# A change to a kernel

A Trainium2 kernel in Tile for eight cores. Each change is traced through the code before it is run; then its result is given, and at the end why.

## The kernel

This version passes the check below.

~~~python
from concourse import mybir
import concourse.bass as bass
from concourse.kernels.custom_comms.operand import get_peer_info
from concourse.libnrt import ArmIdentity, PhysicalAddress, TRN2_NUM_CORES_PER_NODE, logical_to_physical_core_id
ACT = mybir.ActivationFunctionType
ALU = mybir.AluOpType
ET = mybir.EngineType
BF = mybir.dt.bfloat16
F32 = mybir.dt.float32
F32R = mybir.dt.float32r
U32 = mybir.dt.uint32
def input_shard_spec():
    return {
        "L0_attn_x": (("core_a", "core_b"), "hbm", None),
        "L0_c": (("core_a", "core_b"), None),
    }
def bass_arm(k):
    return ArmIdentity(k, n=TRN2_NUM_CORES_PER_NODE)
def root_of(arm):
    return PhysicalAddress.from_phys(logical_to_physical_core_id(arm.logical - arm.logical % 8, arm.node_id_4), node_id=arm.node_id_4)
def kernel(tc, ins, outs):
    nc = tc.nc
    out = outs[0][:, :, :].rearrange("b n c -> (b n) c")
    x_in = ins["L0_attn_x"][0]
    GROUPS = [list(range(8))]
    pid = nc.vector.partition_id()
    pb = nc.vector.snap((pid // 2) * 2, min_val=0, max_val=6)
    with (
        tc.sbuf_pool(name="wp", bufs=1) as wp,
        tc.sbuf_pool(name="act", bufs=1) as ap,
        tc.psum_pool(name="ps", bufs=1) as ps,
        tc.manual_schedule(engines={ET.PE}),
    ):
        def mm(shape=(128, 512), dt=F32):
            return ps.tile(list(shape), dt, name="mm", tag="mm", bufs=4)
        def tp(shape, dt):
            return ps.tile(list(shape), dt, name="tp", tag="tp", bufs=2)
        def sm(shape):
            return ps.tile(list(shape), F32, name="sm", tag="sm", bufs=2)
        x = ap.tile([128, 4, 512], BF, name="x", tag="x")
        nc.sync.dma_start(out=x[:], in_=x_in.rearrange("(t p) c -> p t c", p=128))
        cc = ap.tile([128, 4], BF, name="cc")
        nc.scalar.dma_start(out=cc[:], in_=ins["L0_c"][0].rearrange("(k p) -> p k", p=128), allow_slow_non_contiguous=True)
        wq_n = ap.tile([128, 12, 512], BF, name="wq_n", tag="t24")
        wmod = ap.tile([128, 4, 3072], BF, name="wmod", tag="wmod")
        wpj_n = ap.tile([128, 4, 512], BF, name="wpj_n", tag="wpj_n")
        wq_v = ins["L0_attn_w_qkv"][:, :].rearrange("(o p) c -> p o c", p=128)
        wmod_v = ins["L0_wmod"][:, :].rearrange("(k p) n -> p k n", p=128)
        nc.sync.dma_start(out=wq_n[:, 4:8], in_=wq_v[:, 4:8])
        nc.scalar.dma_start(out=wmod[:, :, 0:1024], in_=wmod_v[:, :, 0:1024])
        nc.sync.dma_start(out=wq_n[:, 8:12], in_=wq_v[:, 8:12])
        nc.scalar.dma_start(out=wq_n[:, 0:4], in_=wq_v[:, 0:4])
        nc.sync.dma_start(out=wpj_n[:], in_=ins["L0_attn_w_proj"][:, :].rearrange("(o p) c -> p o c", p=128))
        bp1 = ap.tile([1, 512], BF, name="bp1")
        nc.scalar.dma_start(out=bp1[:], in_=ins["L0_attn_b_proj"][:].rearrange("(o c) -> o c", o=1))
        nc.sync.dma_start(out=wmod[:, :, 1024:1536], in_=wmod_v[:, :, 1024:1536])
        rbB = ap.tile([128, 8], BF, name="rbB")
        nc.scalar.dma_start(out=rbB[:], in_=ins["L0_ffn_router_bias"][:].partition_broadcast(128))
        gw_n = ap.tile([8, 512], BF, name="gw_n")
        nc.scalar.dma_start(out=gw_n[:], in_=ins["L0_ffn_gate_w"][:, :])
        nc.sync.dma_start(out=wmod[:, :, 1536:3072], in_=wmod_v[:, :, 1536:3072])
        sw2_n = ap.tile([128, 4, 704], BF, name="sw2_n", tag="hs")
        nc.scalar.dma_start(out=sw2_n[:], in_=ins["L0_ffn_sw2"][:, :].rearrange("(o p) c -> p o c", p=128))
        idf = wp.tile([128, 128], F32, name="idf")
        nc.gpsimd.memset(idf[:], 0.0)
        nc.gpsimd.affine_select(out=idf[:], in_=idf[:], compare_op=ALU.not_equal, fill=1.0, base=0,
                                pattern=[[-1, 128]], channel_multiplier=1)
        idb = wp.tile([128, 128], BF, name="idb")
        nc.gpsimd.tensor_copy(idb[:], idf[:])
        iota8 = wp.tile([128, 8], F32, name="iota8")
        nc.gpsimd.iota(iota8[:], pattern=[[1, 8]], base=0, channel_multiplier=0, allow_small_or_imprecise_dtypes=True)
        oneb = wp.tile([128, 128], BF, name="oneb")
        nc.gpsimd.memset(oneb[:], 1.0)
        ltri = wp.tile([128, 128], BF, name="ltri")
        nc.gpsimd.affine_select(out=ltri[:], in_=oneb[:], compare_op=ALU.is_gt, fill=0.0, base=0,
                                pattern=[[1, 128]], channel_multiplier=-1)
        one8 = wp.tile([128, 8], F32, name="one8")
        nc.gpsimd.memset(one8[:], 1.0)
        mhalf = wp.tile([128, 1], F32, name="mhalf")
        nc.gpsimd.memset(mhalf[:], -0.5)
        self_f = ap.tile([48, 4, 4, 32], F32, name="self_f", tag="w2k", bufs=2)
        nc.gpsimd.memset(self_f[:], 0.0)
        for b0 in (0, 32):
            nc.gpsimd.affine_select(out=self_f[:], in_=self_f[:], compare_op=ALU.not_equal, fill=1.0, base=-b0,
                                    pattern=[[-4, 4], [-1, 4], [0, 32]], channel_multiplier=1)
        selr = wp.tile([48, 4, 128], F32R, name="selr")
        nc.vector.tensor_copy(selr[:], self_f[:].rearrange("r c h i -> r c (h i)"))
        warm = ap.tile([128, 1], F32, name="warm")
        nc.scalar.activation(warm[:], mhalf[:], ACT.Silu)
        cs = ap.tile([128, 4], F32, name="cs")
        nc.scalar.activation(cs[:], cc[:], ACT.Silu)
        chl = ap.tile([128, 4, 2], BF, name="chl")
        nc.vector.tensor_copy(chl[:, :, 0], cs[:])
        nc.vector.tensor_tensor(chl[:, :, 1], cs[:], chl[:, :, 0], ALU.subtract)
        crep = ap.tile([128, 4, 2, 128], BF, name="crep", tag="c2k")
        nc.vector.tensor_copy(crep[:], chl[:].unsqueeze(3).to_broadcast([128, 4, 2, 128]))
        def ln_stats(src, name):
            st = ap.tile([128, 4, 6], F32, name=name + "st")
            mv = ap.tile([128, 4, 2], F32, name=name + "mv")
            rs = ap.tile([128, 4], F32, name=name + "rs")
            nm = ap.tile([128, 4], F32, name=name + "nm")
            return st, mv, rs, nm
        def ln_tile(src, dst, bufs, t):
            st, mv, rs, nm = bufs
            nc.vector.bn_stats(st[:, t, :], src)
            nc.vector.bn_aggr(mv[:, t, :], st[:, t, :])
            nc.vector.tensor_scalar_add(mv[:, t, 1:2], mv[:, t, 1:2], 1e-5)
            nc.gpsimd.tensor_tensor(rs[:, t:t + 1], mv[:, t, 1:2], mhalf[:], ALU.pow)
            nc.vector.scalar_tensor_tensor(nm[:, t:t + 1], mv[:, t, 0:1], -1.0, rs[:, t:t + 1], ALU.mult, ALU.mult)
            nc.scalar.activation(dst[:, t, :], src, ACT.Identity, bias=nm[:, t:t + 1], scale=rs[:, t:t + 1])
        z1 = ap.tile([128, 4, 512], F32, name="z1", tag="z")
        b1 = ln_stats(x, "l1")
        st1, mv1, rs1, nm1 = b1
        for t in range(4):
            nc.vector.bn_stats(st1[:, t, :], x[:, t, :])
            nc.vector.bn_aggr(mv1[:, t, :], st1[:, t, :])
        nc.vector.tensor_scalar_add(mv1[:, :, 1], mv1[:, :, 1], 1e-5)
        nc.gpsimd.tensor_tensor(rs1[:], mv1[:, :, 1], mhalf[:].to_broadcast([128, 4]), ALU.pow)
        nc.vector.scalar_tensor_tensor(nm1[:], mv1[:, :, 0], -1.0, rs1[:], ALU.mult, ALU.mult)
        for t in range(4):
            if t % 2:
                nc.vector.tensor_scalar(z1[:, t, :], x[:, t, :], rs1[:, t:t + 1], nm1[:, t:t + 1], ALU.mult, ALU.add)
            else:
                nc.scalar.activation(z1[:, t, :], x[:, t, :], ACT.Identity, bias=nm1[:, t:t + 1], scale=rs1[:, t:t + 1])
        wqT = ap.tile([128, 4, 1536], F32R, name="wqT", tag="wqT")
        flip = [0]
        def evac(dst, src):
            flip[0] ^= 1
            if flip[0]:
                nc.vector.tensor_copy(dst, src)
            else:
                nc.scalar.copy(dst, src)
        def trans_w(nat, nblk, dst, tail=None):
            sizes = [128] * nblk
            if tail:
                sizes[-1] = tail
            for k in range(4):
                for b0 in range(0, nblk, 8):
                    bl = list(range(b0, min(b0 + 8, nblk)))
                    pt = tp([128, 1024], BF)
                    n = 0
                    for b in bl:
                        s = sizes[b]
                        nc.tensor.transpose(pt[:, n:n + s], nat[0:s, b, k * 128:(k + 1) * 128], idb[0:s, 0:s])
                        n += s
                    evac(dst[:, k, b0 * 128:b0 * 128 + n], pt[:, 0:n])
        def trans_q(j):
            for k in range(4):
                pt = tp([128, 512], BF)
                for o in range(4):
                    nc.tensor.transpose(pt[:, o * 128:(o + 1) * 128], wq_n[:, 4 * j + o, k * 128:(k + 1) * 128], idb[:])
                evac(wqT[:, k, j * 512:(j + 1) * 512], pt[:])
        trans_q(1)
        modc = ap.tile([128, 5, 4], F32, name="modc")
        pms = ap.tile([128, 5, 4, 2], F32, name="pms")
        def mods(lo, hi):
            pm = sm([128, 5, 4, 2])
            for i in range(lo, hi):
                j = (0, 1, 3, 4, 5)[i]
                for m in range(4):
                    for k in range(4):
                        nc.tensor.matmul(pm[:, i, m, :], wmod[:, k, j * 512 + m * 128:j * 512 + (m + 1) * 128],
                                         chl[:, k, :], start=k == 0, stop=k == 3)
            nc.vector.tensor_copy(pms[:, lo:hi], pm[:, lo:hi])
            nc.vector.tensor_tensor(modc[:, lo:hi], pms[:, lo:hi, :, 0], pms[:, lo:hi, :, 1], ALU.add)
            for i in (1, 3):
                if lo <= i < hi:
                    nc.vector.tensor_scalar_add(modc[:, i, :], modc[:, i, :], 1.0)
        mods(0, 2)
        hT = ap.tile([128, 4, 512], F32R, name="hT", tag="tC")
        for k in range(4):
            pt = tp([128, 512], F32)
            for t in range(4):
                nc.tensor.transpose(pt[:, t * 128:(t + 1) * 128], z1[:, t, k * 128:(k + 1) * 128], idf[:])
            if k % 2:
                nc.vector.tensor_scalar(hT[:, k, :], pt[:], modc[:, 1, k:k + 1], modc[:, 0, k:k + 1], ALU.mult, ALU.add)
            else:
                nc.scalar.activation(hT[:, k, :], pt[:], ACT.Identity, bias=modc[:, 0, k:k + 1], scale=modc[:, 1, k:k + 1])
        trans_q(2)
        ks = ap.tile([128, 4, 512], F32R, name="ks", tag="tA")
        vs = ap.tile([128, 4, 512], F32R, name="vs", tag="tB")
        for t in range(4):
            pk = mm()
            for k in range(4):
                nc.tensor.matmul(pk[:], hT[:, k, t * 128:(t + 1) * 128], wqT[:, k, 512:1024], start=k == 0, stop=k == 3)
            nc.vector.tensor_relu(ks[:, t, :], pk[:])
            pv = mm()
            for k in range(4):
                nc.tensor.matmul(pv[:], hT[:, k, t * 128:(t + 1) * 128], wqT[:, k, 1024:1536], start=k == 0, stop=k == 3)
            nc.scalar.copy(vs[:, t, :], pv[:])
        onesr = ap.tile([128, 128], F32R, name="onesr")
        nc.vector.tensor_copy(onesr[:], oneb[:])
        pay = ap.tile([128, 4, 34], F32, name="pay")
        pvk = mm()
        pks = sm([128, 4, 2])
        for c in range(4):
            cs_ = slice(c * 128, (c + 1) * 128)
            for t in range(4):
                nc.tensor.matmul(pvk[:, cs_], vs[:, t, cs_], ks[:, t, cs_], start=t == 0, stop=t == 3)
            for t in range(4):
                nc.tensor.matmul(pks[:, c, :], ks[:, t, cs_], onesr[:, 0:2], start=t == 0, stop=t == 3)
        pvk4 = pvk[:].rearrange("p (c q) -> p c q", c=4)
        for h in range(4):
            r = slice(32 * h, 32 * h + 32)
            nc.vector.tensor_copy(pay[r, :, 0:32], pvk4[r, :, r])
        nc.vector.tensor_copy(pay[:, :, 32:34], pks[:])
        every = ap.tile([128, 8, 136], F32, name="every", tag="every")
        with tc.collective(replica_groups=GROUPS, shared_outs=[every[:]], sems=1) as cl:
            (rs_,) = cl.sems
            inc = cl.remote_dma_broadcast_einops(every[:], pay[:].rearrange("p c f -> p (c f)"), remote_sem=rs_, repeat="R p f -> S p R f")
            cl.wait_inc(rs_, inc, acquire=[every[:]])
        trans_q(0)
        qT = ap.tile([128, 4, 512], F32R, name="qT", tag="tD")
        for o in range(4):
            pq = mm()
            for k in range(4):
                nc.tensor.matmul(pq[:], wqT[:, k, o * 128:(o + 1) * 128], hT[:, k, :], start=k == 0, stop=k == 3)
            nc.scalar.activation(qT[:, o, :], pq[:], ACT.Relu)
        wpT = ap.tile([128, 4, 512], F32R, name="wpT", tag="z")
        trans_w(wpj_n, 4, wpT)
        gsB = {}
        for nme, j in (("ga", 2),):
            pg = mm()
            n = 0
            for k in range(4):
                for s in range(2):
                    nc.tensor.matmul(pg[:], crep[:, k, s, :], wmod[:, k, j * 512:(j + 1) * 512], start=n == 0, stop=n == 7)
                    n += 1
            mag = ap.tile([128, 512], F32, name="mag", tag="w2k", bufs=2)
            sg = ap.tile([128, 512], F32, name="sg", tag="w2k", bufs=2)
            gg = wp.tile([128, 512], F32, name=nme)
            nc.vector.tensor_scalar(mag[:], pg[:], -1.0, 0.25, ALU.mult, ALU.max)
            nc.vector.tensor_tensor(mag[:], pg[:], mag[:], ALU.max)
            nc.vector.tensor_scalar(sg[:], pg[:], 0.0, 2.0, ALU.is_ge, ALU.mult)
            nc.vector.scalar_tensor_tensor(gg[:], sg[:], 1.0, mag[:], ALU.subtract, ALU.mult)
            gsB[nme] = gg
        x2 = ap.tile([128, 4, 512], F32, name="x2", tag="tC")
        gab = ap.tile([1, 512], F32R, name="gab", tag="w2k", bufs=2)
        nc.gpsimd.tensor_tensor(gab[:], gsB["ga"][0:1, :], bp1[:], ALU.mult)
        mods(2, 5)
        gbc = wp.tile([128, 4], F32, name="gbc")
        gbt = ap.tile([128, 2, 4], F32, name="gbt")
        nc.vector.tensor_scalar(gbt[:, 0, :], modc[:, 4, :], -1.0, 0.25, ALU.mult, ALU.max)
        nc.vector.tensor_tensor(gbt[:, 0, :], modc[:, 4, :], gbt[:, 0, :], ALU.max)
        nc.vector.tensor_scalar(gbt[:, 1, :], modc[:, 4, :], 0.0, 2.0, ALU.is_ge, ALU.mult)
        nc.vector.scalar_tensor_tensor(gbc[:], gbt[:, 1, :], 1.0, gbt[:, 0, :], ALU.subtract, ALU.mult)
        gT = wp.tile([128, 4, 8], BF, name="gT")
        pgt = tp([128, 32], BF)
        for k in range(4):
            nc.tensor.transpose(pgt[:, k * 8:(k + 1) * 8], gw_n[:, k * 128:(k + 1) * 128], idb[0:8, 0:8])
        nc.vector.tensor_copy(gT[:], pgt[:].rearrange("p (k e) -> p k e", k=4))
        s13 = ap.tile([128, 2, 4, 704], BF, name="s13", tag="s13")
        s1T, s3T = s13[:, 0], s13[:, 1]
        swn = ap.tile([128, 12, 512], BF, name="swn", tag="t24")
        for i, nme in enumerate(("sw1", "sw3")):
            src = ins["L0_ffn_" + nme]
            nc.sync.dma_start(out=swn[:, 6 * i:6 * i + 5, :], in_=src[0:640, :].rearrange("(o p) c -> p o c", p=128))
            nc.sync.dma_start(out=swn[0:64, 6 * i + 5, :], in_=src[640:704, :])
        for o in range(4):
            nc.gpsimd.tensor_scalar(sw2_n[:, o, :], sw2_n[:, o, :], gbc[:, o:o + 1], None, ALU.mult)
        s2T = wp.tile([128, 6, 512], BF, name="s2T")
        def sw_group(g, cp):
            pt = ps.tile([128, 704], BF, name="sm", tag="sm", bufs=2)
            if g < 8:
                for b in range(6):
                    n = 128 if b < 5 else 64
                    nc.tensor.transpose(pt[:, b * 128:b * 128 + n], swn[0:n, 6 * (g // 4) + b, (g % 4) * 128:(g % 4 + 1) * 128], idb[0:n, 0:n])
                cp(s13[:, g // 4, g % 4, :], pt[:])
            else:
                f = g - 8
                w = 128 if f < 5 else 64
                for o in range(4):
                    nc.tensor.transpose(pt[0:w, o * 128:(o + 1) * 128], sw2_n[:, o, f * 128:f * 128 + w], idb[:])
                cp(s2T[0:w, f, :], pt[0:w, 0:512])
        W1f = ap.tile([128, 8 * 1408 + 32], BF, name="W1f", tag="wmod")
        W1 = W1f[:, 0:8 * 1408].rearrange("p (e k h) -> p e k h", e=8, k=4)
        nc.gpsimd.memset(W1f[:, 8 * 1408:], 0.0)
        W3f = wp.tile([128, 8 * 1408 + 32], BF, name="W3f")
        W3 = W3f[:, 0:8 * 1408].rearrange("p (e k h) -> p e k h", e=8, k=4)
        nc.gpsimd.memset(W3f[:, 8 * 1408:], 0.0)
        W2 = ap.tile([128, 8, 3, 512], BF, name="W2", tag="wqT")
        nc.gpsimd.memset(W2[96:128, :, 2, :], 0.0)
        for e in range(8):
            nc.sync.dma_start(out=W1[:, e], in_=ins["L0_ffn_W1"][e].rearrange("(k p) h -> p k h", p=128))
            nc.scalar.dma_start(out=W3[:, e], in_=ins["L0_ffn_W3"][e].rearrange("(k p) h -> p k h", p=128))
            nc.sync.dma_start(out=W2[:, e, 0:2, :], in_=ins["L0_ffn_W2"][e, 0:256, :].rearrange("(k p) h -> p k h", p=128))
            nc.scalar.dma_start(out=W2[0:96, e, 2, :], in_=ins["L0_ffn_W2"][e, 256:352, :])
        BDf = ap.tile([128, 4, 128], F32, name="BDf", tag="w2k", bufs=2)
        nc.gpsimd.memset(BDf[:], 0.0)
        KSf = ap.tile([128, 4, 4], F32, name="KSf")
        nc.gpsimd.memset(KSf[:], 0.0)
        BD = ap.tile([128, 4, 128], F32R, name="BD", tag="c2k")
        KS = ap.tile([128, 4, 4], F32R, name="KS")
        ev = every[:].rearrange("p r (c f) -> p r c f", c=4)
        tot = ap.tile([128, 4, 34], F32, name="tot")
        both = ap.tile([128, 2, 136], F32, name="both")
        nc.vector.tensor_copy(both[:], every[:, bass.ds(pb, 2), :])
        nc.vector.tensor_tensor(tot[:].rearrange("p c f -> p (c f)"), both[:, 0, :], both[:, 1, :], ALU.add)
        for h in range(4):
            r = slice(32 * h, 32 * h + 32)
            nc.vector.tensor_copy(BDf[r, :, r], tot[r, :, 0:32])
            nc.vector.tensor_copy(KSf[r, :, h], tot[r, :, 32])
        nc.vector.tensor_copy(KS[:], KSf[:])
        nc.vector.tensor_copy(BD[:], BDf[:])
        pden = sm([128, 4, 16])
        for t in range(4):
            for c in range(4):
                nc.tensor.matmul(pden[:, t, c * 4:(c + 1) * 4], qT[:, c, t * 128:(t + 1) * 128], KS[:, c, :], start=True, stop=True)
        sw_group(0, nc.scalar.copy)
        rden = ap.tile([128, 4, 16], F32, name="rden")
        nc.vector.tensor_scalar_add(rden[:], pden[:], 1e-15)
        nc.vector.reciprocal(rden[:], rden[:])
        M = ap.tile([128, 4, 512], F32R, name="M", tag="tA")
        for c in range(4):
            pM = mm()
            nc.tensor.matmul(pM[:], BD[:, c, :], wpT[:, c, :], start=True, stop=True)
            nc.vector.tensor_tensor(M[:, c, :], pM[:], gsB["ga"][:], ALU.mult)
        sw_group(1, nc.scalar.copy)
        prd = tp([16, 512], F32)
        for t in range(4):
            nc.tensor.transpose(prd[:, t * 128:(t + 1) * 128], rden[:, t, :], idf[:])
        for g in (2, 3, 4):
            sw_group(g, nc.scalar.copy)
        rdf = ap.tile([16, 512], F32, name="rdf", tag="w2k", bufs=2)
        rdr = ap.tile([48, 512], F32R, name="rdr", tag="rdr")
        nc.vector.memset(rdr[:].bitcast(F32), 0.0)
        nc.vector.tensor_copy(rdf[:], prd[:])
        nc.vector.tensor_copy(rdr[0:16, :], rdf[:])
        nc.vector.tensor_tensor(rdr[32:48, :], rdf[:], rdr[0:16, :], ALU.subtract)
        qn = ap.tile([128, 4, 512], F32R, name="qn", tag="tB")
        for c in range(4):
            pB = mm()
            nc.tensor.matmul(pB[:], selr[:, c, :], rdr[:], start=True, stop=True)
            nc.vector.tensor_tensor(qn[:, c, :], pB[:], qT[:, c, :], ALU.mult)
        for g in (5, 6, 7):
            sw_group(g, nc.scalar.copy)
        z2 = ap.tile([128, 4, 512], F32, name="z2", tag="z")
        b2 = ln_stats(x2, "l2")
        z2b = ap.tile([128, 4, 512], BF, name="z2b", tag="every")
        pas = []
        for t in range(4):
            pa = mm()
            pas.append(pa)
            nc.tensor.matmul(pa[:], idb[:], x[:, t, :], start=True, stop=False)
            nc.tensor.matmul(pa[:], onesr[0:1, :], gab[:], start=False, stop=False)
            for c in range(4):
                nc.tensor.matmul(pa[:], qn[:, c, t * 128:(t + 1) * 128], M[:, c, :], start=False, stop=c == 3)
            ln_tile(pa[:], z2, b2, t)
        hh = ap.tile([128, 4, 512], BF, name="hh")
        hl = ap.tile([128, 4, 512], BF, name="hl", tag="hl")
        for k in range(4):
            pt = tp([128, 512], F32)
            for t in range(4):
                nc.tensor.transpose(pt[:, t * 128:(t + 1) * 128], z2[:, t, k * 128:(k + 1) * 128], idf[:])
            hm = ap.tile([128, 512], F32, name="hm", tag="w2k", bufs=2)
            nc.scalar.activation(hm[:], pt[:], ACT.Identity, bias=modc[:, 2, k:k + 1], scale=modc[:, 3, k:k + 1])
            nc.vector.tensor_copy(hh[:, k, :], hm[:])
            nc.scalar.copy(x2[:, k, :], pas[k][:])
            nc.vector.tensor_tensor(hl[:, k, :], hm[:], hh[:, k, :], ALU.subtract)
        iota_s = ap.tile([128, 1024], mybir.dt.float16, name="iota_s", tag="rdr")
        nc.gpsimd.iota(iota_s[:], pattern=[[1, 1024]], base=0, channel_multiplier=0, allow_small_or_imprecise_dtypes=True)
        plg = sm([128, 4, 8])
        for t in range(4):
            n = 0
            for src in (hh, hl):
                for k in range(4):
                    nc.tensor.matmul(plg[:, t, :], src[:, k, t * 128:(t + 1) * 128], gT[:, k, :], start=n == 0, stop=n == 7)
                    n += 1
        for t in range(4):
            nc.gpsimd.tensor_copy(z2b[:, t, :], z2[:, t, :])
        for g in range(8, 14):
            sw_group(g, nc.scalar.copy)
        sc = ap.tile([128, 4, 8], F32, name="sc")
        nc.scalar.activation(sc[:], plg[:], ACT.Tanh, scale=0.5)
        nc.vector.tensor_scalar(sc[:], sc[:], 0.5, 0.5, ALU.mult, ALU.add)
        sel = ap.tile([128, 4, 8], F32, name="sel")
        nc.vector.tensor_tensor(sel[:], sc[:], rbB[:].unsqueeze(1).to_broadcast([128, 4, 8]), ALU.add)
        mx = ap.tile([128, 4, 8], F32, name="mx")
        mi = ap.tile([128, 4, 8], U32, name="mi")
        for t in range(4):
            nc.vector.max(mx[:, t, :], sel[:, t, :])
            nc.vector.max_index(mi[:, t, :], mx[:, t, :], sel[:, t, :])
        mif = ap.tile([128, 4, 2], F32, name="mif")
        nc.vector.tensor_copy(mif[:], mi[:, :, 0:2])
        io = iota8[:].unsqueeze(1).to_broadcast([128, 4, 8])
        M12 = ap.tile([128, 2, 4, 8], F32, name="M12")
        for j in range(2):
            nc.vector.tensor_tensor(M12[:, j], io, mif[:, :, j:j + 1].to_broadcast([128, 4, 8]), ALU.is_equal)
        maskb = ap.tile([128, 4, 8], BF, name="maskb")
        nc.vector.tensor_tensor(maskb[:], M12[:, 0], M12[:, 1], ALU.add)
        hs = ap.tile([128, 6, 512], BF, name="hs", tag="hs")
        def glu(dst, w, lh1, lh3, eng):
            pa_, pb_ = mm(), mm()
            for k in range(4):
                nc.tensor.matmul(pa_[0:w, :], lh1(k), hh[:, k, :], start=k == 0, stop=k == 3)
            for k in range(4):
                nc.tensor.matmul(pb_[0:w, :], lh3(k), hh[:, k, :], start=k == 0, stop=k == 3)
            sl_ = ap.tile([128, 512], BF, name="sl_", bufs=2)
            nc.scalar.activation(sl_[0:w, :], pa_[0:w, :], ACT.Silu)
            if eng is nc.gpsimd:
                sb_ = ap.tile([128, 512], BF, name="sb_", tag="w2k", bufs=2)
                nc.scalar.copy(sb_[0:w, :], pb_[0:w, :])
                eng.tensor_tensor(dst, sb_[0:w, :], sl_[0:w, :], ALU.mult)
            else:
                eng.tensor_tensor(dst, pb_[0:w, :], sl_[0:w, :], ALU.mult)
        def shared_up(f):
            w = 128 if f < 5 else 64
            glu(hs[0:w, f, :], w, lambda k: s1T[:, k, f * 128:f * 128 + w], lambda k: s3T[:, k, f * 128:f * 128 + w],
                nc.gpsimd if f < 4 else nc.vector)
        shared_up(0)
        prk = sm([128, 5, 8])
        for t in range(4):
            for j in range(t):
                nc.tensor.matmul(prk[:, t, :], oneb[:], maskb[:, j, :], start=j == 0, stop=False)
            nc.tensor.matmul(prk[:, t, :], ltri[:], maskb[:, t, :], start=t == 0, stop=True)
        for t in range(4):
            nc.tensor.matmul(prk[:, 4, :], oneb[:], maskb[:, t, :], start=t == 0, stop=t == 3)
        rk = ap.tile([128, 5, 8], F32, name="rk")
        nc.vector.tensor_copy(rk[:], prk[:])
        cum = ap.tile([128, 8], F32, name="cum")
        nc.vector.tensor_tensor_scan(cum[:], one8[:], rk[:, 4, :], 0.0, ALU.mult, ALU.add)
        nc.vector.tensor_tensor(cum[:], cum[:], rk[:, 4, :], ALU.subtract)
        pe_ = ap.tile([128, 4, 8], F32, name="pe_")
        nc.vector.tensor_tensor(pe_[:], rk[:, 0:4, :], cum[:].unsqueeze(1).to_broadcast([128, 4, 8]), ALU.add)
        t12 = ap.tile([128, 2, 4, 8], F32, name="t12")
        nc.vector.tensor_tensor(t12[:], M12[:], pe_[:].unsqueeze(1).to_broadcast([128, 2, 4, 8]), ALU.mult)
        posf = ap.tile([128, 2, 4], F32, name="posf")
        nc.vector.tensor_reduce(posf[:], t12[:], mybir.AxisListType.X, ALU.add)
        oh = [ap.tile([128, 4, 1024], BF, name=f"oh{j}", tag=("tA", "tB")[j]) for j in range(2)]
        ohs = ap.tile([128, 4, 1024], BF, name="ohs", tag="z")
        with tc.high_priority():
            for t in range(4):
                for j in range(2):
                    nc.vector.tensor_scalar(oh[j][:, t, :], iota_s[:], posf[:, j, t:t + 1], None, ALU.is_equal)
                nc.vector.tensor_tensor(ohs[:, t, :], oh[0][:, t, :], oh[1][:, t, :], ALU.add)
        cnt = ap.tile([1, 2, 8], mybir.dt.int32, name="cnt")
        nc.vector.tensor_scalar_max(cnt[:, 0, :], rk[0:1, 4, :], 1.0)
        nc.vector.tensor_copy(cnt[:, 1, :], cum[0:1, :])
        gt = ap.tile([128, 2, 4], F32, name="gt")
        nc.vector.tensor_tensor(t12[:], M12[:], sc[:].unsqueeze(1).to_broadcast([128, 2, 4, 8]), ALU.mult)
        nc.vector.tensor_reduce(gt[:], t12[:], mybir.AxisListType.X, ALU.add)
        gs = ap.tile([128, 4], F32, name="gs")
        nc.vector.tensor_tensor(gs[:], gt[:, 0, :], gt[:, 1, :], ALU.add)
        nc.vector.tensor_scalar_max(gs[:], gs[:], 1e-12)
        nc.vector.reciprocal(gs[:], gs[:])
        gtb = ap.tile([128, 2, 4], BF, name="gtb")
        nc.vector.tensor_tensor(gtb[:], gt[:], gs[:].unsqueeze(1).to_broadcast([128, 2, 4]), ALU.mult)
        pe_sh = []
        def load_extent(eng, e):
            c = eng.value_load(cnt[0:1, 0, e:e + 1], min_val=1, max_val=512)
            reg = eng.shape_register(e)
            eng.move_shape([reg], [[(1, c)]])
            return reg
        shared_up(1)
        shared_up(2)
        for e in range(4):
            pe_sh.append(load_extent(nc.tensor, e))
        shared_up(3)
        zsc = ap.tile([128, 4, 1536], BF, name="zsc")
        nc.gpsimd.memset(zsc[:, :, 1024:1536], 0.0)
        for hf in range(2):
            pts = [mm() for _ in range(4)]
            for e in range(4 + 2 * hf, 6 + 2 * hf):
                pe_sh.append(load_extent(nc.tensor, e))
            for t in range(4):
                for k in range(4):
                    nc.tensor.matmul(pts[k][:], z2b[:, t, k * 128:(k + 1) * 128],
                                     ohs[:, t, hf * 512:(hf + 1) * 512], start=t == 0, stop=t == 3)
            for k in range(4):
                dst = zsc[:, k, hf * 512:(hf + 1) * 512]
                if k % 2:
                    nc.vector.tensor_scalar(dst, pts[k][:], modc[:, 3, k:k + 1], modc[:, 2, k:k + 1], ALU.mult, ALU.add)
                else:
                    nc.scalar.activation(dst, pts[k][:], ACT.Identity, bias=modc[:, 2, k:k + 1], scale=modc[:, 3, k:k + 1])
        shared_up(4)
        shared_up(5)
        pgs = sm([128, 8])
        for i in range(8):
            n = 0
            for j in range(2):
                for t in range(4):
                    nc.tensor.matmul(pgs[:, i:i + 1], oh[j][:, t, i * 128:(i + 1) * 128], gtb[:, j, t:t + 1], start=n == 0, stop=n == 7)
                    n += 1
        gsl = ap.tile([128, 8], F32, name="gsl")
        nc.vector.tensor_copy(gsl[:], pgs[:])
        ohT = ap.tile([128, 8, 512], BF, name="ohT", tag="tA")
        glt = ap.tile([128, 6, 3, 512], BF, name="glt", tag="t24")
        nc.gpsimd.memset(glt[:], 0.0)
        yE = ap.tile([128, 2, 4, 512], BF, name="yE", tag="tD")
        nc.gpsimd.memset(yE[:], 0.0)
        ysc = ap.tile([128, 4, 1536], BF, name="ysc", tag="s13")
        wins = [ap.tile([128, 4, 512], BF, name="win0", tag="x"), ap.tile([128, 4, 512], BF, name="win1", tag="wpj_n")]
        gst = [nc.gpsimd.value_load(cnt[0:1, 1, e:e + 1], min_val=0, max_val=1024) for e in range(7)]
        with tc.manual_schedule(engines={ET.Activation, ET.DVE}):
            act_sh, dve_sh, dst_ = [], [], []
            for e in range(8):
                dst_.append(nc.vector.value_load(cnt[0:1, 1, e:e + 1], min_val=0, max_val=1024))
                act_sh.append(load_extent(nc.scalar, e))
                dve_sh.append(load_extent(nc.vector, e))
            def window(e):
                nc.vector.tensor_copy(wins[e % 2][:], zsc[:, :, bass.ds(dst_[e], 512)])
            def up(e):
                win = wins[e % 2]
                for f in range(3):
                    w = 128 if f < 2 else 96
                    pa_, pb_ = mm(), mm()
                    for p_, Wf in ((pa_, W1f), (pb_, W3f)):
                        for k in range(4):
                            o = e * 1408 + k * 352 + f * 128
                            nc.tensor.matmul(p_[:].shape_from_register(pe_sh[e]), Wf[:, o:o + 128],
                                             win[:, k, :].shape_from_register(pe_sh[e]), start=k == 0, stop=k == 3)
                    nc.scalar.activation(glt[0:w, e % 2, f, :].shape_from_register(act_sh[e]),
                                         pa_[0:w, :].shape_from_register(act_sh[e]), ACT.Silu)
                    nc.scalar.activation(glt[0:w, 2 + e % 2, f, :].shape_from_register(act_sh[e]),
                                         pb_[0:w, :].shape_from_register(act_sh[e]), ACT.Copy)
                pt = ps.tile([128, 512], BF, name="sm", tag="sm", bufs=2)
                for t in range(4):
                    nc.tensor.transpose(pt[:, t * 128:(t + 1) * 128], ohs[:, t, e * 128:(e + 1) * 128], idb[:])
                nc.scalar.copy(ohT[:, e, :], pt[:])
            def down(e):
                nc.vector.tensor_tensor(glt[:, 4 + e % 2], glt[:, e % 2], glt[:, 2 + e % 2], ALU.mult)
                if e + 2 < 8:
                    window(e + 2)
                for d in range(4):
                    py = tp([128, 512], F32)
                    for f in range(3):
                        nc.tensor.matmul(py[:].shape_from_register(pe_sh[e]), W2[:, e, f, d * 128:(d + 1) * 128],
                                         glt[:, 4 + e % 2, f, :].shape_from_register(pe_sh[e]), start=f == 0, stop=f == 2)
                    if d % 2:
                        nc.scalar.activation(yE[:, e % 2, d, :].shape_from_register(act_sh[e]),
                                             py[:].shape_from_register(act_sh[e]), ACT.Copy, scale=gbc[:, d:d + 1])
                    else:
                        nc.vector.tensor_scalar(yE[:, e % 2, d, :].shape_from_register(dve_sh[e]),
                                                py[:].shape_from_register(dve_sh[e]), gbc[:, d:d + 1], None, ALU.mult)
                if e < 7:
                    nc.gpsimd.tensor_copy(ysc[:, :, bass.ds(gst[e], 512)], yE[:, e % 2])
                else:
                    nc.vector.tensor_copy(ysc[:, :, bass.ds(dst_[e], 512)], yE[:, e % 2])
            window(0)
            window(1)
            up(0)
            for e in range(1, 8):
                up(e)
                down(e - 1)
            down(7)
        yrow = ap.tile([128, 8, 512], BF, name="yrow", tag="tB")
        pys = [mm() for _ in range(4)]
        def shared_down(t, fs=range(6)):
            for f in fs:
                w = 128 if f < 5 else 64
                nc.tensor.matmul(pys[t][:], hs[0:w, f, t * 128:(t + 1) * 128], s2T[0:w, f, :], start=f == 0, stop=False)
        def y_rows(i):
            pt = tp([128, 512], BF)
            for d in range(4):
                nc.tensor.transpose(pt[:, d * 128:(d + 1) * 128], ysc[:, d, i * 128:(i + 1) * 128], idb[:])
            if i % 2:
                nc.vector.tensor_scalar(yrow[:, i, :], pt[:], gsl[:, i:i + 1], None, ALU.mult)
            else:
                nc.scalar.activation(yrow[:, i, :], pt[:], ACT.Copy, scale=gsl[:, i:i + 1])
        shared_down(0)
        y_rows(0)
        y_rows(1)
        shared_down(1, range(0, 3))
        y_rows(2)
        y_rows(3)
        shared_down(1, range(3, 6))
        for i in range(4, 8):
            y_rows(i)
        y = ap.tile([128, 4, 512], BF, name="y", tag="hl")
        ov = out.rearrange("(r t p) c -> t p r c", r=8, t=4)
        fin = [ap.tile([128, 2, 8, 512], BF, name=f"fin{t}", tag=("wmod", "wqT")[t]) for t in range(2)]
        peers = {}
        for k in range(TRN2_NUM_CORES_PER_NODE):
            me = bass_arm(k)
            peers[k] = (me.logical % 8, get_peer_info(me.pa, root_of(me)))
        with tc.collective(replica_groups=GROUPS, shared_outs=[fin[0][:], fin[1][:]], sems=4) as cl:
            for t in range(4):
                if t > 1:
                    shared_down(t)
                for i in range(8):
                    nc.tensor.matmul(pys[t][:], ohT[:, i, t * 128:(t + 1) * 128], yrow[:, i, :], start=False, stop=i == 7)
                nc.vector.tensor_tensor(y[:, t, :], pys[t][:], x2[:, t, :], ALU.add)
            cl.wait_entry_barrier(synchronizes=[fin[0][:], fin[1][:]])
            for arm in tc.SwitchCoreId([ET.Pool, ET.SP, ET.Activation], n=TRN2_NUM_CORES_PER_NODE):
                rank, _ = peers[int(arm)]
                base = arm.logical - rank
                if rank:
                    _, peer = peers[int(arm)]
                    for t in range(4):
                        cl.remote_dma(fin[t // 2][:, t % 2, rank], y[:, t, :], remote_sem=cl.sems[t],
                                      pid=peer.peer_pid, routing_id=peer.peer_routing_id, dma_engine_mask=peer.peer_dma_mask)
                else:
                    tot = sum(i.peer_dma_mask.bit_count() for k, (r, i) in peers.items() if r and bass_arm(k).logical - r == base)
                    for t in range(4):
                        q = (nc.sync, nc.scalar)[t % 2]
                        q.dma_start(out=ov[t][:, 0], in_=y[:, t, :])
                        cl.wait_inc(cl.sems[t], tot, acquire=[fin[t // 2][:, t % 2, 1:8]])
                        q.dma_start(out=ov[t][:, 1:8], in_=fin[t // 2][:, t % 2, 1:8])
~~~

## The check

Each version is built for the chip and then run in the instruction-level simulator with its race detector on. The run must end, and the outputs must be finite and agree with the reference within bounds. A version can fail by a data race, a semaphore race, a deadlock, NaN or inf, wrong values, a read of memory that it has not written, or a refusal by the build. The simulator fills memory that was never written with NaN and refuses most reads of bytes that still belong to an earlier tile. Tile gives a tile its slot at its first write; tiles of one tag take their slots in the order in which the code first writes them, while other ready work may be reordered; a deadlock over slots is found when the kernel is built.

## Change 1, to the kernel above

~~~diff
--- before.py
+++ after.py
@@ -29,7 +29,7 @@
         tc.sbuf_pool(name="wp", bufs=1) as wp,
         tc.sbuf_pool(name="act", bufs=1) as ap,
         tc.psum_pool(name="ps", bufs=1) as ps,
-        tc.manual_schedule(engines={ET.PE}),
+        tc.manual_schedule(engines={ET.PE, ET.Pool}),
     ):
         def mm(shape=(128, 512), dt=F32):
             return ps.tile(list(shape), dt, name="mm", tag="mm", bufs=4)
@@ -52,15 +52,15 @@
         nc.scalar.dma_start(out=wq_n[:, 0:4], in_=wq_v[:, 0:4])
         nc.sync.dma_start(out=wpj_n[:], in_=ins["L0_attn_w_proj"][:, :].rearrange("(o p) c -> p o c", p=128))
         bp1 = ap.tile([1, 512], BF, name="bp1")
-        nc.scalar.dma_start(out=bp1[:], in_=ins["L0_attn_b_proj"][:].rearrange("(o c) -> o c", o=1))
+        nc.sync.dma_start(out=bp1[:], in_=ins["L0_attn_b_proj"][:].rearrange("(o c) -> o c", o=1))
         nc.sync.dma_start(out=wmod[:, :, 1024:1536], in_=wmod_v[:, :, 1024:1536])
         rbB = ap.tile([128, 8], BF, name="rbB")
-        nc.scalar.dma_start(out=rbB[:], in_=ins["L0_ffn_router_bias"][:].partition_broadcast(128))
+        nc.sync.dma_start(out=rbB[:], in_=ins["L0_ffn_router_bias"][:].partition_broadcast(128))
         gw_n = ap.tile([8, 512], BF, name="gw_n")
-        nc.scalar.dma_start(out=gw_n[:], in_=ins["L0_ffn_gate_w"][:, :])
+        nc.sync.dma_start(out=gw_n[:], in_=ins["L0_ffn_gate_w"][:, :])
         nc.sync.dma_start(out=wmod[:, :, 1536:3072], in_=wmod_v[:, :, 1536:3072])
         sw2_n = ap.tile([128, 4, 704], BF, name="sw2_n", tag="hs")
-        nc.scalar.dma_start(out=sw2_n[:], in_=ins["L0_ffn_sw2"][:, :].rearrange("(o p) c -> p o c", p=128))
+        nc.sync.dma_start(out=sw2_n[:], in_=ins["L0_ffn_sw2"][:, :].rearrange("(o p) c -> p o c", p=128))
         idf = wp.tile([128, 128], F32, name="idf")
         nc.gpsimd.memset(idf[:], 0.0)
         nc.gpsimd.affine_select(out=idf[:], in_=idf[:], compare_op=ALU.not_equal, fill=1.0, base=0,
@@ -78,15 +78,9 @@
         nc.gpsimd.memset(one8[:], 1.0)
         mhalf = wp.tile([128, 1], F32, name="mhalf")
         nc.gpsimd.memset(mhalf[:], -0.5)
-        self_f = ap.tile([48, 4, 4, 32], F32, name="self_f", tag="w2k", bufs=2)
-        nc.gpsimd.memset(self_f[:], 0.0)
-        for b0 in (0, 32):
-            nc.gpsimd.affine_select(out=self_f[:], in_=self_f[:], compare_op=ALU.not_equal, fill=1.0, base=-b0,
-                                    pattern=[[-4, 4], [-1, 4], [0, 32]], channel_multiplier=1)
-        selr = wp.tile([48, 4, 128], F32R, name="selr")
-        nc.vector.tensor_copy(selr[:], self_f[:].rearrange("r c h i -> r c (h i)"))
         warm = ap.tile([128, 1], F32, name="warm")
         nc.scalar.activation(warm[:], mhalf[:], ACT.Silu)
+        zsc = ap.tile([128, 4, 1536], BF, name="zsc")
         cs = ap.tile([128, 4], F32, name="cs")
         nc.scalar.activation(cs[:], cc[:], ACT.Silu)
         chl = ap.tile([128, 4, 2], BF, name="chl")
@@ -116,6 +110,14 @@
             nc.vector.bn_aggr(mv1[:, t, :], st1[:, t, :])
         nc.vector.tensor_scalar_add(mv1[:, :, 1], mv1[:, :, 1], 1e-5)
         nc.gpsimd.tensor_tensor(rs1[:], mv1[:, :, 1], mhalf[:].to_broadcast([128, 4]), ALU.pow)
+        self_f = ap.tile([48, 4, 4, 32], F32, name="self_f", tag="w2k", bufs=2)
+        nc.gpsimd.memset(self_f[:], 0.0)
+        for b0 in (0, 32):
+            nc.gpsimd.affine_select(out=self_f[:], in_=self_f[:], compare_op=ALU.not_equal, fill=1.0, base=-b0,
+                                    pattern=[[-4, 4], [-1, 4], [0, 32]], channel_multiplier=1)
+        selr = wp.tile([48, 4, 128], F32R, name="selr")
+        nc.vector.tensor_copy(selr[:], self_f[:].rearrange("r c h i -> r c (h i)"))
+        nc.gpsimd.memset(zsc[:, :, 1024:1536], 0.0)
         nc.vector.scalar_tensor_tensor(nm1[:], mv1[:, :, 0], -1.0, rs1[:], ALU.mult, ALU.mult)
         for t in range(4):
             if t % 2:
@@ -169,7 +171,7 @@
         mods(0, 2)
         hT = ap.tile([128, 4, 512], F32R, name="hT", tag="tC")
         for k in range(4):
-            pt = tp([128, 512], F32)
+            pt = mm()
             for t in range(4):
                 nc.tensor.transpose(pt[:, t * 128:(t + 1) * 128], z1[:, t, k * 128:(k + 1) * 128], idf[:])
             if k % 2:
@@ -209,6 +211,25 @@
             (rs_,) = cl.sems
             inc = cl.remote_dma_broadcast_einops(every[:], pay[:].rearrange("p c f -> p (c f)"), remote_sem=rs_, repeat="R p f -> S p R f")
             cl.wait_inc(rs_, inc, acquire=[every[:]])
+        BDf = ap.tile([128, 4, 128], F32, name="BDf", tag="tA")
+        nc.gpsimd.memset(BDf[:], 0.0)
+        KSf = ap.tile([128, 4, 4], F32, name="KSf")
+        nc.gpsimd.memset(KSf[:], 0.0)
+        pg = mm()
+        n = 0
+        for k in range(4):
+            for s in range(2):
+                nc.tensor.matmul(pg[:], crep[:, k, s, :], wmod[:, k, 1024:1536], start=n == 0, stop=n == 7)
+                n += 1
+        gg = wp.tile([128, 512], F32, name="gg")
+        mag = ap.tile([128, 512], F32, name="mag", tag="w2k", bufs=2)
+        sg = ap.tile([128, 512], F32, name="sg", tag="w2k", bufs=2)
+        nc.scalar.copy(gg[:], pg[:])
+        nc.vector.tensor_scalar(mag[:], gg[:], 0.25, 0.25, ALU.max, ALU.subtract)
+        nc.vector.tensor_scalar(sg[:], gg[:], 0.0, 0.5, ALU.is_ge, ALU.mult)
+        nc.vector.tensor_scalar(gg[:], gg[:], -0.25, None, ALU.min)
+        nc.gpsimd.tensor_tensor(mag[:], mag[:], sg[:], ALU.add)
+        nc.gpsimd.tensor_tensor(gg[:], gg[:], mag[:], ALU.add)
         trans_q(0)
         qT = ap.tile([128, 4, 512], F32R, name="qT", tag="tD")
         for o in range(4):
@@ -218,32 +239,9 @@
             nc.scalar.activation(qT[:, o, :], pq[:], ACT.Relu)
         wpT = ap.tile([128, 4, 512], F32R, name="wpT", tag="z")
         trans_w(wpj_n, 4, wpT)
-        gsB = {}
-        for nme, j in (("ga", 2),):
-            pg = mm()
-            n = 0
-            for k in range(4):
-                for s in range(2):
-                    nc.tensor.matmul(pg[:], crep[:, k, s, :], wmod[:, k, j * 512:(j + 1) * 512], start=n == 0, stop=n == 7)
-                    n += 1
-            mag = ap.tile([128, 512], F32, name="mag", tag="w2k", bufs=2)
-            sg = ap.tile([128, 512], F32, name="sg", tag="w2k", bufs=2)
-            gg = wp.tile([128, 512], F32, name=nme)
-            nc.vector.tensor_scalar(mag[:], pg[:], -1.0, 0.25, ALU.mult, ALU.max)
-            nc.vector.tensor_tensor(mag[:], pg[:], mag[:], ALU.max)
-            nc.vector.tensor_scalar(sg[:], pg[:], 0.0, 2.0, ALU.is_ge, ALU.mult)
-            nc.vector.scalar_tensor_tensor(gg[:], sg[:], 1.0, mag[:], ALU.subtract, ALU.mult)
-            gsB[nme] = gg
         x2 = ap.tile([128, 4, 512], F32, name="x2", tag="tC")
         gab = ap.tile([1, 512], F32R, name="gab", tag="w2k", bufs=2)
-        nc.gpsimd.tensor_tensor(gab[:], gsB["ga"][0:1, :], bp1[:], ALU.mult)
-        mods(2, 5)
-        gbc = wp.tile([128, 4], F32, name="gbc")
-        gbt = ap.tile([128, 2, 4], F32, name="gbt")
-        nc.vector.tensor_scalar(gbt[:, 0, :], modc[:, 4, :], -1.0, 0.25, ALU.mult, ALU.max)
-        nc.vector.tensor_tensor(gbt[:, 0, :], modc[:, 4, :], gbt[:, 0, :], ALU.max)
-        nc.vector.tensor_scalar(gbt[:, 1, :], modc[:, 4, :], 0.0, 2.0, ALU.is_ge, ALU.mult)
-        nc.vector.scalar_tensor_tensor(gbc[:], gbt[:, 1, :], 1.0, gbt[:, 0, :], ALU.subtract, ALU.mult)
+        nc.gpsimd.tensor_tensor(gab[:], gg[0:1, :], bp1[:], ALU.mult)
         gT = wp.tile([128, 4, 8], BF, name="gT")
         pgt = tp([128, 32], BF)
         for k in range(4):
@@ -256,8 +254,6 @@
             src = ins["L0_ffn_" + nme]
             nc.sync.dma_start(out=swn[:, 6 * i:6 * i + 5, :], in_=src[0:640, :].rearrange("(o p) c -> p o c", p=128))
             nc.sync.dma_start(out=swn[0:64, 6 * i + 5, :], in_=src[640:704, :])
-        for o in range(4):
-            nc.gpsimd.tensor_scalar(sw2_n[:, o, :], sw2_n[:, o, :], gbc[:, o:o + 1], None, ALU.mult)
         s2T = wp.tile([128, 6, 512], BF, name="s2T")
         def sw_group(g, cp):
             pt = ps.tile([128, 704], BF, name="sm", tag="sm", bufs=2)
@@ -274,34 +270,31 @@
                 cp(s2T[0:w, f, :], pt[0:w, 0:512])
         W1f = ap.tile([128, 8 * 1408 + 32], BF, name="W1f", tag="wmod")
         W1 = W1f[:, 0:8 * 1408].rearrange("p (e k h) -> p e k h", e=8, k=4)
-        nc.gpsimd.memset(W1f[:, 8 * 1408:], 0.0)
         W3f = wp.tile([128, 8 * 1408 + 32], BF, name="W3f")
         W3 = W3f[:, 0:8 * 1408].rearrange("p (e k h) -> p e k h", e=8, k=4)
-        nc.gpsimd.memset(W3f[:, 8 * 1408:], 0.0)
         W2 = ap.tile([128, 8, 3, 512], BF, name="W2", tag="wqT")
-        nc.gpsimd.memset(W2[96:128, :, 2, :], 0.0)
         for e in range(8):
             nc.sync.dma_start(out=W1[:, e], in_=ins["L0_ffn_W1"][e].rearrange("(k p) h -> p k h", p=128))
-            nc.scalar.dma_start(out=W3[:, e], in_=ins["L0_ffn_W3"][e].rearrange("(k p) h -> p k h", p=128))
+            nc.sync.dma_start(out=W3[:, e], in_=ins["L0_ffn_W3"][e].rearrange("(k p) h -> p k h", p=128))
             nc.sync.dma_start(out=W2[:, e, 0:2, :], in_=ins["L0_ffn_W2"][e, 0:256, :].rearrange("(k p) h -> p k h", p=128))
-            nc.scalar.dma_start(out=W2[0:96, e, 2, :], in_=ins["L0_ffn_W2"][e, 256:352, :])
-        BDf = ap.tile([128, 4, 128], F32, name="BDf", tag="w2k", bufs=2)
-        nc.gpsimd.memset(BDf[:], 0.0)
-        KSf = ap.tile([128, 4, 4], F32, name="KSf")
-        nc.gpsimd.memset(KSf[:], 0.0)
+            nc.sync.dma_start(out=W2[0:96, e, 2, :], in_=ins["L0_ffn_W2"][e, 256:352, :])
+        nc.gpsimd.memset(W1f[:, 8 * 1408:], 0.0)
+        nc.gpsimd.memset(W3f[:, 8 * 1408:], 0.0)
+        nc.gpsimd.memset(W2[96:128, :, 2, :], 0.0)
         BD = ap.tile([128, 4, 128], F32R, name="BD", tag="c2k")
         KS = ap.tile([128, 4, 4], F32R, name="KS")
         ev = every[:].rearrange("p r (c f) -> p r c f", c=4)
         tot = ap.tile([128, 4, 34], F32, name="tot")
         both = ap.tile([128, 2, 136], F32, name="both")
-        nc.vector.tensor_copy(both[:], every[:, bass.ds(pb, 2), :])
-        nc.vector.tensor_tensor(tot[:].rearrange("p c f -> p (c f)"), both[:, 0, :], both[:, 1, :], ALU.add)
-        for h in range(4):
-            r = slice(32 * h, 32 * h + 32)
-            nc.vector.tensor_copy(BDf[r, :, r], tot[r, :, 0:32])
-            nc.vector.tensor_copy(KSf[r, :, h], tot[r, :, 32])
-        nc.vector.tensor_copy(KS[:], KSf[:])
-        nc.vector.tensor_copy(BD[:], BDf[:])
+        with tc.high_priority():
+            nc.vector.tensor_copy(both[:], every[:, bass.ds(pb, 2), :])
+            nc.vector.tensor_tensor(tot[:].rearrange("p c f -> p (c f)"), both[:, 0, :], both[:, 1, :], ALU.add)
+            for h in range(4):
+                r = slice(32 * h, 32 * h + 32)
+                nc.vector.tensor_copy(BDf[r, :, r], tot[r, :, 0:32])
+                nc.vector.tensor_copy(KSf[r, :, h], tot[r, :, 32])
+            nc.vector.tensor_copy(KS[:], KSf[:])
+            nc.vector.tensor_copy(BD[:], BDf[:])
         pden = sm([128, 4, 16])
         for t in range(4):
             for c in range(4):
@@ -314,11 +307,18 @@
         for c in range(4):
             pM = mm()
             nc.tensor.matmul(pM[:], BD[:, c, :], wpT[:, c, :], start=True, stop=True)
-            nc.vector.tensor_tensor(M[:, c, :], pM[:], gsB["ga"][:], ALU.mult)
+            nc.vector.tensor_tensor(M[:, c, :], pM[:], gg[:], ALU.mult)
         sw_group(1, nc.scalar.copy)
         prd = tp([16, 512], F32)
         for t in range(4):
             nc.tensor.transpose(prd[:, t * 128:(t + 1) * 128], rden[:, t, :], idf[:])
+        mods(2, 5)
+        gbc = wp.tile([128, 4], F32, name="gbc")
+        gbt = ap.tile([128, 2, 4], F32, name="gbt")
+        nc.vector.tensor_scalar(gbt[:, 0, :], modc[:, 4, :], -1.0, 0.25, ALU.mult, ALU.max)
+        nc.vector.tensor_tensor(gbt[:, 0, :], modc[:, 4, :], gbt[:, 0, :], ALU.max)
+        nc.vector.tensor_scalar(gbt[:, 1, :], modc[:, 4, :], 0.0, 2.0, ALU.is_ge, ALU.mult)
+        nc.vector.scalar_tensor_tensor(gbc[:], gbt[:, 1, :], 1.0, gbt[:, 0, :], ALU.subtract, ALU.mult)
         for g in (2, 3, 4):
             sw_group(g, nc.scalar.copy)
         rdf = ap.tile([16, 512], F32, name="rdf", tag="w2k", bufs=2)
@@ -346,6 +346,12 @@
             for c in range(4):
                 nc.tensor.matmul(pa[:], qn[:, c, t * 128:(t + 1) * 128], M[:, c, :], start=False, stop=c == 3)
             ln_tile(pa[:], z2, b2, t)
+        for o in range(4):
+            nc.vector.tensor_scalar(sw2_n[:, o, :], sw2_n[:, o, :], gbc[:, o:o + 1], None, ALU.mult)
+        glt = ap.tile([128, 6, 3, 512], BF, name="glt", tag="t24")
+        nc.gpsimd.memset(glt[:, 0:4], 0.0)
+        yE = ap.tile([128, 2, 4, 512], BF, name="yE", tag="tD")
+        nc.gpsimd.memset(yE[:], 0.0)
         hh = ap.tile([128, 4, 512], BF, name="hh")
         hl = ap.tile([128, 4, 512], BF, name="hl", tag="hl")
         for k in range(4):
@@ -355,7 +361,6 @@
             hm = ap.tile([128, 512], F32, name="hm", tag="w2k", bufs=2)
             nc.scalar.activation(hm[:], pt[:], ACT.Identity, bias=modc[:, 2, k:k + 1], scale=modc[:, 3, k:k + 1])
             nc.vector.tensor_copy(hh[:, k, :], hm[:])
-            nc.scalar.copy(x2[:, k, :], pas[k][:])
             nc.vector.tensor_tensor(hl[:, k, :], hm[:], hh[:, k, :], ALU.subtract)
         iota_s = ap.tile([128, 1024], mybir.dt.float16, name="iota_s", tag="rdr")
         nc.gpsimd.iota(iota_s[:], pattern=[[1, 1024]], base=0, channel_multiplier=0, allow_small_or_imprecise_dtypes=True)
@@ -366,6 +371,8 @@
                 for k in range(4):
                     nc.tensor.matmul(plg[:, t, :], src[:, k, t * 128:(t + 1) * 128], gT[:, k, :], start=n == 0, stop=n == 7)
                     n += 1
+        for k in range(4):
+            nc.scalar.copy(x2[:, k, :], pas[k][:])
         for t in range(4):
             nc.gpsimd.tensor_copy(z2b[:, t, :], z2[:, t, :])
         for g in range(8, 14):
@@ -456,8 +463,6 @@
         for e in range(4):
             pe_sh.append(load_extent(nc.tensor, e))
         shared_up(3)
-        zsc = ap.tile([128, 4, 1536], BF, name="zsc")
-        nc.gpsimd.memset(zsc[:, :, 1024:1536], 0.0)
         for hf in range(2):
             pts = [mm() for _ in range(4)]
             for e in range(4 + 2 * hf, 6 + 2 * hf):
@@ -484,10 +489,6 @@
         gsl = ap.tile([128, 8], F32, name="gsl")
         nc.vector.tensor_copy(gsl[:], pgs[:])
         ohT = ap.tile([128, 8, 512], BF, name="ohT", tag="tA")
-        glt = ap.tile([128, 6, 3, 512], BF, name="glt", tag="t24")
-        nc.gpsimd.memset(glt[:], 0.0)
-        yE = ap.tile([128, 2, 4, 512], BF, name="yE", tag="tD")
-        nc.gpsimd.memset(yE[:], 0.0)
         ysc = ap.tile([128, 4, 1536], BF, name="ysc", tag="s13")
         wins = [ap.tile([128, 4, 512], BF, name="win0", tag="x"), ap.tile([128, 4, 512], BF, name="win1", tag="wpj_n")]
         gst = [nc.gpsimd.value_load(cnt[0:1, 1, e:e + 1], min_val=0, max_val=1024) for e in range(7)]
~~~

### Trace

1. Hunks in order.
 - `manual_schedule` gains `ET.Pool`: Pool issues in written order.
 - bp1, rbB, gw_n and sw2_n loads go from scalar to sync.
 - self_f/selr (tag w2k) move behind the rs1 pow; `zsc` and its memset move early.
 - hT's transposes use `mm()` (4 banks) instead of `tp`.
 - BDf goes from w2k to tA; BDf/KSf memsets move behind the first collective.
 - The gate is recomputed as `gg` with new arithmetic, before `trans_q(0)`.
 - `mods(2, 5)` and gbc move behind prd (tags sm, wmod).
 - sw2_n scaling moves to vector, behind the ln loop.
 - W3 and the W2 tail load on sync; the W1f/W3f/W2 memsets follow the loads.
 - The every-sum block gets high priority.
 - glt/yE memsets move up, and glt is cleared only in 0:4.
 - The x2 copies move behind plg.

2. Gate values. Old: sign(g)·max(|g|, 0.25), with +1 at g = 0. New: mag = max(g, .25) − .25, sg = .5 if g ≥ 0 else 0, gg = min(g, −.25), then their sum.
 - g = 1: .75 + .5 − .25 = 1.
 - g = 0.1: 0 + .5 − .25 = .25.
 - g = 0: .25.
 - g = −0.1: 0 + 0 − .25 = −.25.
 - g = −2: −2.
 The values agree up to fp32 rounding. `sg` and `mag` read gg before the in-place `min`, and that write-after-read is tracked by Tile. The two Pool adds read only SBUF (mag, sg, gg); the PSUM tile pg is read by `nc.scalar.copy(gg[:], pg[:])`, so Pool's lack of a PSUM port, which the Trainium skill states on its PSUM page, is respected. The names gsB and "ga" have no remaining use: M and gab both take `gg`.

3. w2k, two slots. First writes run self_f, mag, sg, gab, rdf, hm ×4, sb_ ×4. mag takes the second slot; sg needs self_f free, which needs only the selr copy on DVE. gab (Pool) needs mag or sg free, and both are last read by the two Pool adds placed ahead of gab. rdf takes the other slot. hm0 takes the slot of rdf or gab; rdf ends at the subtract into rdr, gab at the pa matmuls. No holder waits on its successor.

4. tA: ks, BDf, M, oh0, ohT. `nc.gpsimd.memset(BDf[:], 0.0)` waits for ks's last readers, the pvk/pks matmuls, which stand earlier on PE and feed pay. M's first write needs BDf free, whose last reader is `tensor_copy(BD[:], BDf[:])`; pM reads BD anyway, so that is satisfied. BDf is 2 KiB per partition beside ks's 8 KiB, so tA does not grow. BD (c2k) needs crep free: its last reader is now pg, before trans_q(0).

5. wmod, one slot, is the hard place. W1f's first write, `nc.sync.dma_start(out=W1[:, e], ...)`, now stands in the code ahead of `mods(2, 5)`, which still reads wmod 1536:3072. Does W1f overwrite wmod, or hang? A release depends on all accessors of the old tile, so W1f waits for the mods(2,5) matmuls. Does PE need anything held behind W1f to reach them?
 - pden: KS, whose KSf memset is earlier on Pool.
 - sw_group(0): swn, loaded on sync and written before W1.
 - pM: BD, wpT, gg, all earlier.
 - sw_group(1): swn again.
 - prd: rden, from DVE.
 - mods: chl and one sm slot.
 Pool meanwhile sits at `memset(W1f[:, 8 * 1408:])`; what PE needs from Pool up to mods(2,5) stands before that point: idb, idf, oneb, rs1, KSf, BDf, gg and the broadcast into `every`. On sync, later W2 and W3 loads feed only expert work. The chain ends.

6. The sm slots on that stretch: pden A, sw_group(0) B, sw_group(1) A after the rden read, pm B after sw0's copy, then g = 2 in A. Each is evacuated by scalar or vector from inputs already produced. Closed.

7. Pool's list further, in order: W1f, W3f, W2 memsets (W2 needs wqT's readers, the qT matmuls, done); ln pow for t = 0..3; glt, yE; iota_s; z2b copies; the hs products for f = 0..3; seven gst loads; ysc copies.
 - pa t needs gab, onesr, qn, M, none behind the pow.
 - The four pa tiles fill all four mm banks; no fifth mm tile is asked for until shared_up(0).
 - glt (t24) needs swn free: sw_groups 0..7 all precede the pa loop on PE.
 - yE (tD) needs qT free: last read by the qn products.
 - iota_s (rdr) needs the pB matmuls.
 - z2b (every) needs the `both` copy.
 - hs product 0 needs sw2_n free: groups 8..13 precede shared_up(0) on PE.
 Each wait points backward.

8. x2 behind plg: `scalar.copy(x2[:, k, :], pas[k][:])` frees mm before glu's tiles. PE between them issues the z2 transposes in tp, plg, then sw_groups 8..13 in sm, with no mm. x2 in tC follows hT, whose last use is pq. Nothing reads x2 before the final add.

9. Is glt 4:6 read unwritten? `tensor_tensor(glt[:, 4 + e % 2], glt[:, e % 2], glt[:, 2 + e % 2])` writes the whole [128, 3, 512] before down's matmuls, for e = 0, 1, a middle e = 4 and 7. Its inputs lie in 0:4, cleared by the memset, including partitions 96:128 of f = 2. Covered.

10. W tails: expert 7's last slice starts at 7·1408 + 1056 + 256 = 11168 and ends at 11296 = 8·1408 + 32, inside the memset tail. Memsets after the loads touch disjoint bytes (columns 11264 on; partitions 96:128 of k = 2), so their order is immaterial.

11. sw2_n scaling needs gbc, which now comes from mods(2,5); the vector op is written after both, and groups 8..13 read afterwards. hm's modc rows 2 and 3 are likewise written earlier. hT reads rows 0 and 1, from mods(0,2). The mm tile for hT is [128, 512] F32, one bank, with fp32 transposes as before.

12. DMA moves: loads carry no cast or transpose, so sync is legal for all. The final collective's Pool arm stays last in Pool's order. How the collective's ready signals sit under a manual Pool order is not printed; the printed order sends pay before anything depending on peers.

13. Weighing: no fault was met. The riskiest access is W1f's load ahead of the last wmod read; it closes because the release covers the mods(2,5) matmuls and nothing they need lies behind the Pool memset. The forecast is a pass, with the remaining risk in a slot deadlock.

Verdict before the run: it passes the check (chance of passing: 80 in 100).

### Result

The version passed the check.

## Why change 1 passed

A near version read memory that it had not written, or went out of bounds:

~~~text
concourse.bass_interp.WorkerFailure: Worker process crashed during simulation: 1 (exit code 1), 2 (exit code 1), 3 (exit code 1), 4 (exit code 1), 5 (exit code 1), 6 (exit code 1), 7 (exit code 1), 8 (exit code 1)
Worker 1 raised RuntimeError: Attempt to read data for sbuf tensor glt_1296 (id: 115) accessed memory that's potentially conflicting with
- swn_504 (line 252, id: 54)
(The other workers' errors are in this exception's `raised`, and on stderr.)
~~~

From that version to this one:

~~~diff
--- before.py
+++ after.py
@@ -349,4 +349,8 @@
         for o in range(4):
             nc.vector.tensor_scalar(sw2_n[:, o, :], sw2_n[:, o, :], gbc[:, o:o + 1], None, ALU.mult)
+        glt = ap.tile([128, 6, 3, 512], BF, name="glt", tag="t24")
+        nc.gpsimd.memset(glt[:, 0:4], 0.0)
+        yE = ap.tile([128, 2, 4, 512], BF, name="yE", tag="tD")
+        nc.gpsimd.memset(yE[:], 0.0)
         hh = ap.tile([128, 4, 512], BF, name="hh")
         hl = ap.tile([128, 4, 512], BF, name="hl", tag="hl")
@@ -486,7 +490,4 @@
         nc.vector.tensor_copy(gsl[:], pgs[:])
         ohT = ap.tile([128, 8, 512], BF, name="ohT", tag="tA")
-        glt = ap.tile([128, 6, 3, 512], BF, name="glt", tag="t24")
-        nc.vector.memset(glt[96:128, 0:4, 2, :], 0.0)
-        yE = ap.tile([128, 2, 4, 512], BF, name="yE", tag="tD")
         ysc = ap.tile([128, 4, 1536], BF, name="ysc", tag="s13")
         wins = [ap.tile([128, 4, 512], BF, name="win0", tag="x"), ap.tile([128, 4, 512], BF, name="win1", tag="wpj_n")]
~~~

The risk is a read wider than its write. In `up`, both `nc.scalar.activation` calls write `glt[0:w, ...]` through `.shape_from_register(act_sh[e])`, so only the first c columns of 512, with c loaded from `cnt` (`min_val=1`). Then `down` reads everything: `nc.vector.tensor_tensor(glt[:, 4 + e % 2], glt[:, e % 2], glt[:, 2 + e % 2], ALU.mult)`, 128 partitions × 3 × 512. Slots 0 to 3 are inputs; slots 4 and 5 are fully written by that product.

`nc.gpsimd.memset(glt[:, 0:4], 0.0)` gives all four inputs every column, so the narrower clear is enough. It waits for `swn`, the earlier `t24` tile, whose last readers are `sw_group` 0 to 7, issued on PE before the `pa` loop.

The near version cleared only `glt[96:128, 0:4, 2, :]`. Everywhere else in slots 0 to 3, the blocks of f = 2 on partitions 0 to 95 included, the columns past c still belonged to earlier `t24` tiles, mainly to `swn`, which the message names: `glt_1296` against `swn_504`. It names no instruction, but the product in `down` is the only code that reads slots 0 to 3, and slots 4 and 5 are written whole before they are read.

`yE` has the same pattern: extent-limited writes, then whole copies into `ysc`. `nc.gpsimd.memset(yE[:], 0.0)` covers it; the near version had no such clear, but the error shown is the one at `glt`, so no run shown tests that read. The rule comes from the simulator's message and the check text; the widths come from the code.

On a chip. No chip run of this version is shown, and a pass in the simulator leaves that open.

The trace in hindsight. Step 9 decided it: the product's inputs "lie in 0:4, cleared by the memset", and slots 4:6 are written whole before `down`'s matmuls. It did not say why the clear matters, namely the extent-limited columns, and step 13 ranked the `W1f` load as riskier. Step 7 treated `yE` only as a `tD` slot question; its whole-width read by the `ysc` copy was left unclosed. Recounts hold: 11168 and 11296 in step 10, and the gate samples in step 2. Step 12 rests on input dtypes and on collective ready signals that are not printed. The pass settles, for the simulator, the slot-deadlock doubt and the Pool-order doubt.

To carry over. When a clear is narrowed or moved, compare it with the full width of each later read, and credit only those writes between that are sure to fill their part whole: writes limited by a shape register leave the remaining columns to the clear alone.
